# A change to a kernel

A Trainium2 kernel in raw Bass. Each change is traced through the code before it is run; then its result is given, and at the end why.

## The inputs

From the reference program:

~~~python
kernel_name = 'mk_early_fusion_d1_tok_img2048_r4_0b6e7c'
~~~

The reference program's inputs, by name, type and shape:

~~~text
x: float32 [8, 256, 64, 2]
txt: float32 [8, 128, 512]
L0_tok_log_dt: float32 [256]
L0_tok_B_ri: float32 [256, 64, 2]
L0_tok_inv_A_real: float32 [256, 64]
L0_tok_A_imag: float32 [256, 64]
L0_attn_Wq: float32 [512, 512]
L0_attn_Wk: float32 [128, 512]
L0_attn_Wv: float32 [128, 512]
L0_attn_Wo: float32 [512, 512]
L0_ffn_gate_w: float32 [64, 512]
L0_ffn_w_gate: float32 [64, 512, 352]
L0_ffn_w_up: float32 [64, 512, 352]
L0_ffn_w_down: float32 [64, 352, 512]
L0_ffn_sw_gate: float32 [512, 704]
L0_ffn_sw_up: float32 [512, 704]
L0_ffn_sw_down: float32 [704, 512]
~~~

## The kernel

This version passes the check below. Parts that the changes do not touch are left out, as marked.

~~~python
from contextlib import ExitStack
import numpy as np
import concourse.bass as bass
from concourse import mybir
F32 = mybir.dt.float32
F32R = mybir.dt.float32r
BF16 = mybir.dt.bfloat16
U32 = mybir.dt.uint32
ALU = mybir.AluOpType
ACT = mybir.ActivationFunctionType
AX = mybir.AxisListType
P = 128
# ... lines 13 to 29 left out
        self.KC, self.NT, self.SEQ, self.D, self.IS = D // P, SEQ // P, SEQ, D, IS
# ... lines 31 to 63 left out
class Late:
    def __init__(self, arena, KC, D, E, SEQ, CAP, I):
# ... lines 66 to 71 left out
        self.rows = part(arena, n, [3, D + E])
# ... lines 73 to 75 left out
        self.after = n
# ... lines 77 to 81 left out
def load_gate_up(sp, place, w_gate, w_up, p, done):
    for e in range(2):
        for g, w in enumerate((w_gate, w_up)):
            sp.dma_start(place[:, e, g], w[2 * p + e].rearrange("(p k) i -> p k i", p=P)).then_inc(done, 16)
def load_down(sp, place, w_down, p, done):
    I = w_down.shape[1]
    full = I // P
    for e in range(2):
        sp.dma_start(place[:, e, 0:full, :], w_down[2 * p + e][0:full * P, :].rearrange("(c p) d -> p c d", p=P))\
            .then_inc(done, 16)
        sp.dma_start(place[0:I - full * P, e, full, :], w_down[2 * p + e][full * P:I, :]).then_inc(done, 16)
def state_space_phase(nc, x, log_dt, B_ri, inv_A_real, A_imag, ident_in, h_dram, bulk, arena, late,
# ... lines 94 to 101 left out
    with ExitStack() as ctx:
# ... lines 103 to 106 left out
        def sem(name):
            return ctx.enter_context(nc.semaphore(name))
# ... lines 109 to 137 left out
        D = Wq.shape[1]
# ... lines 139 to 141 left out
        NW = len(weights)
        NX = NW - Wo.shape[0] // P
        rows = bulk[:, 0:NW * D].rearrange("p (n d) -> p n d", n=NW)
# ... lines 145 to 164 left out
        q_ready = sem("ss_q_ready")
# ... lines 166 to 182 left out
        def _(sp):
# ... lines 184 to 193 left out
            for n, (wm, o) in enumerate(weights):
                sp.dma_start(rows[:, n], wm[o * P:(o + 1) * P, :]).then_inc(w_loaded, 16)
# ... lines 196 to 210 left out
        def _(act):
# ... lines 212 to 215 left out
            nc.scalar.activation(minus_one, ident, ACT.Copy, scale=-1.0).then_inc(minus_ready, 1)
            def weights_low(n):
                act.wait_ge(w_left, n + 1)
                nc.scalar.activation(halves(n)[1], turned_bank(2), ACT.Copy).then_inc(w_lo_done, 1)
            for n in range(NW):
                act.wait_ge(w_turned, n + 1)
                nc.scalar.activation(halves(n)[0], turned_bank(n % 2), ACT.Copy).then_inc(w_hi_done, 1)
# ... lines 223 to 225 left out
            nc.scalar.activation(gwT[:], psK[:, NW % 2, 0:KC * NE].rearrange("p (k e) -> p k e", k=KC), ACT.Copy)\
# ... lines 227 to 230 left out
            nc.scalar.activation(minus_zi, Za[:, 1], ACT.Copy, scale=-1.0).then_inc(minus_zi_ready, 1)
# ... lines 232 to 236 left out
            def last_squares(q):
                hs = slice(q * QCH, (q + 1) * QCH)
# ... lines 239 to 243 left out
            for k in range(NCHUNK):
# ... lines 245 to 247 left out
                for s in range(2 if k < NCHUNK - 1 else 1):
                    nc.scalar.activation(out[:, k % 2, s].rearrange("p h b -> p (h b)"), result_bank(k, s), ACT.Copy)\
                        .then_inc(evacuated[s], 1)
                if k % 2 == 1 and k // 2 + 2 < HALF // QCH:
                    act.wait_ge(q_ready, k // 2 + 1)
                    last_squares(k // 2 + 2)
        @block.vector
        def _(dve):
# ... lines 256 to 330 left out
            def products(hs, old, new, z, count):
                nh = hs.stop - hs.start
                t = [bt[:, j * 2048:j * 2048 + nh * count].rearrange("p (h a) -> p h a", a=count) for j in range(2)]
                zb = [a[:, hs].rearrange("p (h a) -> p h a", a=1).to_broadcast([P, nh, count]) for a in z]
# ... lines 335 to 349 left out
            every = slice(0, HALF)
            for i in range(1, 4):
                n = 2 ** i
                m = link(sums(*products(every, slice(0, n), slice(n, 2 * n), power[i], n)))
            dve.sem_inc(q_half, 1)
            n = STEP // 4
            odd = products(every, slice(1, n, 2), slice(n + 1, 2 * n, 2), power[4], n // 2)
# ... lines 357 to 361 left out
            def basis(q):
                hs = slice(q * QCH, (q + 1) * QCH)
                n = STEP // 2
                wait(dve, q_ready, q)
                odd = products(hs, slice(1, n, 2), slice(n + 1, 2 * n, 2), power[5], n // 2)
                dve.wait_ge(q_squared, q + 2)
                even_powers(squares32[:, q % 2], hs, n)
                sums(*odd).then_inc(q_ready, 1)
            dve.wait_ge(w_turned, NW + 1)
            for k in range(NCHUNK):
                hs = slice(k * CHUNK, (k + 1) * CHUNK)
# ... lines 373 to 389 left out
        def _(pe):
# ... lines 391 to 403 left out
            def weights_left(n):
                pe.wait_ge(w_hi_done, n + 1)
                wait(pe, w_lo_done, n)
                for k in range(KC):
                    ks = slice(k * P, (k + 1) * P)
                    T.matmul(psK[:, 2, ks], rows[:, n, ks], ident, start=True, stop=False)
                    m = T.matmul(psK[:, 2, ks], minus_one, halves(n)[0][:, k, :], start=False, stop=True)
                m.then_inc(w_left, 1)
            for n in range(NW + 1):
                wait(pe, w_hi_done, n - 1)
                for k in range(KC):
                    ks = slice(k * P, (k + 1) * P)
                    if n < NW:
                        m = T.transpose(psK[:, n % 2, ks], rows[:, n, ks], ident)
# ... lines 418 to 424 left out
            for k in range(NCHUNK):
                pe.wait_ge(q_ready, k // 2 + 1)
# ... lines 427 to 430 left out
                for i in range(HPB):
                    for t in range(4):
                        for s in range(2):
                            half = slice(64 * s, 64 * s + 64)
# ... lines 435 to 440 left out
def shape_constants(B, SEQ, E, CAP):
    HD = 32
    NT = SEQ // P
    inv = (np.float32(1.0) / np.float32(10000.0) ** (np.arange(0, HD, 2, dtype=np.float32) / np.float32(HD))).astype(np.float32)
    f = np.arange(SEQ, dtype=np.float32)[:, None] * inv[None]
    emb = np.concatenate([f, f], axis=-1)
    sign = np.where(np.arange(HD) < HD // 2, -1.0, 1.0).astype(np.float32)
    tiles = lambda a: np.ascontiguousarray(a.reshape(NT, P, HD).transpose(1, 0, 2))
# ... lines 449 to 468 left out
def attention_phase(nc, h_dram, txt, tabs, WxT, WoT, gwT, acc, xrow, x2T_dram, slot_table, consts, bulk,
# ... lines 470 to 472 left out
    D = NA * STEP
    SEQ = S0 + txt.shape[1]
    NT = SEQ // P
    KC = D // P
    NH, NKV, HD = 16, 4, 32
    REP = NH // NKV
    NTILE = REP + 1
    E, TOPK, CAP = 64, 6, 64
    SPLIT = 3 * HD
    QR = SPLIT + 1
    NSLOT = E * CAP
    RING = 2 * REP
    EPS = 1e-5
    with ExitStack() as ctx:
        def sb(name, shape, dt=F32):
            return ctx.enter_context(nc.sbuf_tensor(name, shape, dt))
        def sem(name):
            return ctx.enter_context(nc.semaphore("at_" + name))
        ident = late.ident
        ones = sb("at_ones", [P, HD])
        upper = sb("at_upper", [P, 2, P], BF16)
        cos = sb("at_cos", [P, NT, HD])[:]
        sin = sb("at_sin", [P, NT, HD])[:]
# ... lines 496 to 510 left out
        r1 = part(arena, 10752, [NT, NTILE, P])
        r2 = part(arena, 12672, [2, NTILE, P])
        qhi = part(arena, 13952, [NTILE, SEQ], F32R)
        qlo = part(arena, 15872, [NTILE, SEQ], F32R)
        qb = part(late.arena, 7168, [REP, SEQ], BF16)
        kb = part(late.arena, 7936, [NKV, SEQ], BF16)
        vv = part(arena, 27008, [3, NT, NKV * HD])
        QT = part(arena, 17792, [NH + NKV, SEQ], F32R)[0:QR]
        maxes = sb("at_maxes", [P, 2, NT, HD])[:]
        mrow = sb("at_mrow", [P, 2, NT, HD])[:]
        PT = bulk[:].rearrange("p (r t q) -> p r t q", r=RING, t=NT)
        sT = part(arena, 28160, [SEQ])
        rcol = sb("at_rcol", [P, SEQ // HD])
        oT = part(arena, 25472, [NKV, SEQ])
        x2_rows = part(late.arena, 8704, [NT, D + E])
        x2_last = bulk[:, 7488:7488 + NT * (D + E)].rearrange("p (s d) -> p s d", s=NT)
        def x2_of(d):
            return x2_last if d == B - 1 else x2_rows
        x2T = sb("at_x2T", [P, KC, SEQ])
        lg = sb("at_lg", [P, NT, E])
        mx = sb("at_mx", [P, NT, 8])
        mi = sb("at_mi", [P, NT, 8], U32)
        mf = sb("at_mf", [P, NT, 8])
        nm = sb("at_nm", [P, NT])
        es = part(late.arena, late.after, [NT, E])
        ssum = sb("at_ssum", [P, NT])
        rsum = sb("at_rsum", [P, NT])
        iota = sb("at_iota", [P, E])
        slot0 = sb("at_slot0", [P, E])
        hot = sb("at_hot", [P, NT * TOPK, E], BF16)
        mask = sb("at_mask", [P, NT, E], BF16)
        base = sb("at_base", [P, E])
        pos = es
        over = lg[:]
        start = nc.sbuf_base
        hv = sb("at_hv", [P, NT * TOPK, E])
        threes = nc.alloc_sbuf_tensor_at("at_threes", [P, NT, TOPK // 2, E], BF16, offset=start)[:]
        sf = sb("at_sf", [P, NT * TOPK])
        si = sb("at_si", [P, 2, NT * TOPK], U32)
        tokf = sb("at_tokf", [P, NT])
        toki = sb("at_toki", [P, 2, NT], U32)
        upf = PT[:, 0, 0, 0:2 * P].rearrange("p (a t) -> p a t", a=2)
        ps = ctx.enter_context(nc.psum_tensor("at_ps", [P, 8, 512], F32))
        ident_ok = sem("ident_ok")
        consts_in, consts_ok, ones_ok, table_set = sem("consts_in"), sem("consts_ok"), sem("ones_ok"), sem("table_set")
        a_in, var_ready, rstd_ready, xn_ready = sem("a_in"), sem("var_ready"), sem("rstd_ready"), sem("xn_ready")
        x_turned, xhi_ready, xlo_ready = sem("x_turned"), sem("xhi_ready"), sem("xlo_ready")
        q_ready, kv_ready, rope_q, rope_k = sem("q_ready"), sem("kv_ready"), sem("rope_q"), sem("rope_k")
# ... lines 559 to 564 stand in the diff
        sums_done, pv_done = sem("sums_done"), sem("pv_done")
        divide_step, o_ready, ohi_ready, olo_ready = sem("divide_step"), sem("o_ready"), sem("ohi_ready"), sem("olo_ready")
        r_in, proj_done, h2_ready = sem("r_in"), sem("proj_done"), sem("h2_ready")
        var2_ready, rstd2_ready, x2_ready = sem("var2_ready"), sem("rstd2_ready"), sem("x2_ready")
        x2_turned, x2T_ready, logits_ready, lg_copied = sem("x2_turned"), sem("x2T_ready"), sem("logits_ready"), sem("lg_copied")
        gmax_ready, gexp_ready, mask_ready = sem("gmax_ready"), sem("gexp_ready"), sem("mask_ready")
        pos_ready, pos_read, place_ready = sem("pos_ready"), sem("pos_read"), sem("place_ready")
        slot_rows_ready, score_rows, slots_ready = sem("slot_rows_ready"), sem("score_rows"), sem("slots_ready")
        h2_stored, x2_stored, x2T_stored, scattered = sem("h2_stored"), sem("x2_stored"), sem("x2T_stored"), [sem(f"scattered{i}") for i in range(2)]
        stats_step, row_step, route_step = sem("stats_step"), sem("row_step"), sem("route_step")
        rstd_step, rstd_step2, slot_step = sem("rstd_step"), sem("rstd_step2"), sem("slot_step")
        w_staged = [sem(f"w_staged{i}") for i in range(3)]
        w_hi, w_lo = sem("w_hi"), sem("w_lo")
        scores_stored = sem("scores_stored")
        pads_in, table_in, carried = sem("pads_in"), sem("table_in"), sem("carried")
        x2_in, x2hi_ready, x2lo_ready = sem("x2_in"), sem("x2hi_ready"), sem("x2lo_ready")
        s_gate_done, s_up_done, s_down_done = sem("s_gate_done"), sem("s_up_done"), sem("s_down_done")
        s_silu_done, s_mult_done = sem("s_silu_done"), sem("s_mult_done")
        s_hi_done, s_lo_done, so_ready = sem("s_hi_done"), sem("s_lo_done"), sem("so_ready")
        block = ctx.enter_context(nc.Block())
        SC, SW = shared.SC, shared.SW
        w_gate, w_up, w_down, sw_gate, sw_up, sw_down = experts
        pair_gu, pair_d = pair_places(bulk, KC, w_gate.shape[2], (w_gate.shape[2] + P - 1) // P, D)
        def piece(n):
            if n < 2 * KC:
                g, k = n // KC, n % KC
                return shared.gu_raw[:, 1, g, k, :], shared.gu[:, 0, g, k, :], shared.gu[:, 1, g, k, :]
            c = n - 2 * KC
            return shared.d_raw[0:SW[c], 1, c, :], shared.d[0:SW[c], 0, c, :], shared.d[0:SW[c], 1, c, :]
        PIECES = 2 * KC + SC
        PIECE_SLOT = {5 + n: (n,) for n in range(8)}
        def gate_bank(i, c):
            return (5, 3)[(i + c) % 2]
        def out_bank(s):
            return (2, 5, 2)[s]
# ... lines 600 to 603 left out
        UNITS = NH * NT
        HALF_UNITS = UNITS // 2
# ... lines 606 to 626 left out
        STACK = 16 * (2 * 6 + P // HD)
        def unit(u):
            half, v = u // HALF_UNITS, u % HALF_UNITS
            return half, v // 2 % NT, v // (2 * NT), 2 * half + v % 2
        def raw_units(b, n):
            if b == 0 and n < REP:
                return 0, range(HALF_UNITS + PER_SLOT * n, HALF_UNITS + PER_SLOT * (n + 1))
            if -1 <= b < B - 1 and n >= RAW_FROM and (b >= 0 or n < RAW_FROM + REP):
                return b + 1, range(PER_SLOT * (n - RAW_FROM), PER_SLOT * (n - RAW_FROM + 1))
            return b + 1, ()
        def raw_bank(a, u):
            return (7, 4)[u % 2] if a == 0 and u >= HALF_UNITS else 5 + u % 2
        def flags(b):
            return tuple(0 <= b - k < B for k in range(-1, 4))
        ITERATIONS = range(-1, B)
        SCATTERS = NT * TOPK
        SCATTERED_LAST = 6
        @block.sync
        def _(sp):
            def rows_in(dst, b, done):
                for s in range(S0 // P):
                    sp.dma_start(dst[:, s, :].rearrange("p (a d) -> p a d", a=NA),
                                 h_dram[b, :, s * P:(s + 1) * P, :].rearrange("a p d -> p a d")).then_inc(done, 16)
                sp.dma_start(dst[:, S0 // P:NT, :], txt[b].rearrange("(s p) d -> p s d", p=P)).then_inc(done, 16)
            def stack(half):
                for g in (2 * half, 2 * half + 1):
                    rows = slice(HD * g, HD * (g + 1))
                    heads = slice(REP * g, REP * (g + 1))
                    for n, part in enumerate((qhi, qlo, qhi)):
                        sp.dma_start(QT[HD * n:HD * (n + 1), heads, :].bitcast(F32),
                                     part[rows, 0:REP, :].bitcast(F32)).then_inc(stacked[half], 16)
                    for n, part in enumerate((qhi, qhi, qlo)):
                        sp.dma_start(QT[HD * n:HD * (n + 1), NH + g, :].bitcast(F32),
                                     part[rows, REP, :].bitcast(F32)).then_inc(stacked[half], 16)
            def stack_max(half):
                heads = slice(half * NH // 2, (half + 1) * NH // 2)
                for j in range(P // HD):
# ... lines 664 to 670 stand in the diff
                    sp.dma_start(shared.gu_raw[:, 1, g], w.rearrange("(k p) i -> p k i", p=P)).then_inc(w_staged[g], 16)
                sp.wait_ge(x2T_stored, 16 * (B - 3))
                shared_rows_in(0)
            def shared_rows_in(i):
                wait(sp, s_up_done, SC * i)
                sp.dma_start(shared.x2_raw[:, 1], x2T_dram[i]).then_inc(x2_in, 16)
            def store_turned(d):
                sp.wait_ge(x2T_ready, KC * (d + 1))
                sp.dma_start(x2T_dram[d], x2T[:]).then_inc(x2T_stored, 16)
            def store_rows(d):
                sp.wait_ge(x2_ready, NT * (d + 1))
                sp.dma_start(xrow[d * SEQ:(d + 1) * SEQ, 0:D].rearrange("(s p) d -> p s d", p=P),
                             x2_of(d)[:, :, 0:D]).then_inc(x2_stored, 16)
            def store_scores(d):
                sp.wait_ge(score_rows, d + 1)
                sp.dma_start(xrow[d * SEQ:(d + 1) * SEQ, D:D + E].rearrange("(s p) d -> p s d", p=P),
                             x2_of(d)[:, :, D:D + E]).then_inc(scores_stored, 16)
            def store_sums(c):
                sp.wait_ge(h2_ready, NT * (c + 1))
                sp.dma_start(acc[c * SEQ:(c + 1) * SEQ, :].rearrange("(s p) d -> p s d", p=P), hr[:])\
                    .then_inc(h2_stored, 16)
            rows_in(xn, 0, a_in)
            sp.dma_start(ident, ident_in).then_inc(ident_ok, 16)
            for dst, src in ((cos, cos_in), (sin, sin_in), (upf, upper_in),
                             (tokf[:], tok_in), (iota[:], slot_in[0]), (slot0[:], slot_in[1])):
                sp.dma_start(dst, src).then_inc(consts_in, 16)
            sp.wait_ge(ones_ok, 1)
            sp.dma_start(xrow[B * SEQ:B * SEQ + CAP, :], x2_rows[0:CAP, 0, :]).then_inc(pads_in, 16)
            sp.dma_start(acc[B * SEQ:B * SEQ + CAP, :], x2_rows[0:CAP, 0, 0:D]).then_inc(pads_in, 16)
            for b in ITERATIONS:
                nxt, main, prev, prev2, prev3 = flags(b)
                a, c, d, e = b + 1, b - 1, b - 2, b - 3
                if main:
                    wait(sp, scores_ready, NH * b)
                    stack(1)
# ... lines 706 to 720 left out
                if prev3 and not nxt:
# ... lines 722 to 725 left out
                if prev3 and nxt:
# ... lines 727 to 729 left out
                if nxt:
                    sp.wait_ge(qhi_ready, NTILE * (a + 1))
                    sp.wait_ge(qlo_ready, NTILE * (a + 1))
# ... lines 733 to 762 left out
            for done in scattered:
                sp.wait_ge(done, 16 * SCATTERS * B // 2)
# ... lines 765 to 769 left out
            for done in (h2_stored, x2_stored, x2T_stored, scores_stored):
                sp.wait_ge(done, 16 * B)
        @block.tensor
        def _(pe):
            T = nc.tensor
            pe.wait_ge(ident_ok, 16)
            pe.wait_ge(ones_ok, 1)
            def product(out, xs, x_cols, ws, w_cols, steps=range(3 * KC)):
                for n in steps:
                    k, (xa, wa) = n // 3, ((0, 0), (0, 1), (1, 0))[n % 3]
                    m = T.matmul(out, xs[:, xa, k, x_cols], ws[:, wa, k, w_cols], start=(n == 0),
                                 stop=(n == 3 * KC - 1))
                return m
            def scores(b, h):
                if h in (0, NH // 2):
                    pe.wait_ge(stacked[2 * h // NH], STACK * (b + 1))
                wait(pe, probs_ready, NH * b + h)
                for kt in range(NT):
                    m = T.matmul(ps[:, kt, 0:SEQ], QT[:, NH + h // REP, kt * P:(kt + 1) * P], QT[:, h, :],
                                 start=True, stop=True)
                m.then_inc(scores_ready, 1)
            def values(G, q):
                if not 0 <= G < NKV * B:
                    return
                b, g = G // NKV, G % NKV
                kt, sums = q % NT, 1 - q // NT
                if q == 0:
                    pe.wait_ge(probs_ready, REP * (G + 1))
                    wait(pe, divide_step, DIVIDE_STEPS * (G - 1) + 1 if G else 0)
                    wait(pe, max_ready, 0 if G else UNITS)
                if q == NT:
                    pe.wait_ge(v_copied, NT * (b + 1))
                    wait(pe, o_ready, G)
                for j in range(REP):
                    w = ones[:, :] if sums else vv[:, b % 3, kt, HD * g:HD * (g + 1)]
                    m = T.matmul(ps[HD * j:HD * (j + 1), 3 + sums, 0:SEQ], w, PT[:, (REP * G + j) % RING, kt, :],
                                 start=(kt == 0), stop=(kt == NT - 1))
                if q == NT - 1:
                    m.then_inc(sums_done, 1)
                if q == 2 * NT - 1:
                    m.then_inc(pv_done, 1)
# ... lines 811 to 819 stand in the diff
            def turn_x(a, k):
                if k == 0:
                    pe.wait_ge(xn_ready, NT * (a + 1))
                    wait(pe, max_ready, HALF_UNITS if a == 1 else UNITS * a)
                if k >= 2:
                    pe.wait_ge(xlo_ready, KC * a + k - 1)
                for s in range(NT):
                    m = T.transpose(ps[:, 5 + k % 2, s * P:(s + 1) * P], xn[:, s, k * P:(k + 1) * P], ident)
                m.then_inc(x_turned, 1)
            def project_q(a, s):
                pe.wait_ge(xhi_ready, KC * (a + 1))
                pe.wait_ge(xlo_ready, KC * (a + 1))
                wait(pe, rope_q, NT * a + s)
                product(ps[:, 5, 0:NH * HD], xT, slice(s * P, (s + 1) * P), WxT, slice(0, NH * HD)).then_inc(q_ready, 1)
            def project_kv(a, s):
                wait(pe, rope_k, NT * a + s)
                wait(pe, v_copied, NT * a + s)
                product(ps[:, 6, 0:2 * NKV * HD], xT, slice(s * P, (s + 1) * P), WxT,
                        slice(NH * HD, (NH + 2 * NKV) * HD)).then_inc(kv_ready, 1)
            def turn_heads(a, i):
                r = (REP, 0, 1, 2, 3)[i]
                if i == 0:
                    pe.wait_ge(rope_q, NT * (a + 1))
                    pe.wait_ge(rope_add, NT * (a + 1))
                    pe.wait_ge(v_copied, NT * (a + 1))
                if i >= 3:
                    pe.wait_ge(qlo_ready, NTILE * a + i - 2)
                if i == 2:
                    wait(pe, lg_copied, a - 2)
                    wait(pe, max_ready, UNITS if a == 1 else 0)
                for s in range(NT):
                    m = T.transpose(ps[:, 5 + i % 3, s * P:(s + 1) * P], r1[:, s, r, :], ident)
                m.then_inc(heads_turned, 1)
            def project_out(c, i, bank=7):
                s, piece = i // 4, i % 4
# ... lines 855 to 865 left out
                m = product(ps[:, bank, :], oTs, slice(s * P, (s + 1) * P), WoT, slice(0, D),
# ... lines 867 to 932 left out
            for b in ITERATIONS:
                nxt, main, prev, prev2, prev3 = flags(b)
                a, c, d, e = b + 1, b - 1, b - 2, b - 3
                for n in range(NH):
                    G, steps = NKV * b + n // REP - 1, VALUE_STEPS[n % REP]
# ... lines 938 to 954 left out
                    if prev3 and n == 4:
# ... lines 956 to 991 left out
                turn_x2(B - 2, k, (7, 6))
            for i in range(4):
                project_out(B - 1, i, 0)
            logits(B - 2)
            for i in range(4, 12):
                project_out(B - 1, i, i // 4)
            shared_unit(0)
            places(B - 2)
            shared_unit(1)
            shared_unit(2)
            turn_x2(B - 1, 0, (0, 1))
            turn_x2(B - 1, 1, (0, 1))
            shared_unit(3)
            turn_x2(B - 1, 2, (0, 1))
            turn_x2(B - 1, 3, (0, 1))
            shared_unit(4)
            logits(B - 1, 0)
            for u in range(5, 9):
                shared_unit(u)
            places(B - 1)
            for u in range(9, SHARED_UNITS * EARLY):
                shared_unit(u)
        @block.scalar
        def _(act):
            A = nc.scalar
            act.wait_ge(ones_ok, 1)
            def normalised(a, s):
                act.wait_ge(rstd_ready, a + 1)
                A.activation(xn[:, s, :], xn[:, s, :], ACT.Identity, bias=shift[:, s:s + 1],
                             scale=rstd[:, s:s + 1]).then_inc(xn_ready, 1)
            def exponentials(b, n):
                N = NH * b + n
                if N >= RING:
                    act.wait_ge(pv_done, N // REP - 1)
                act.wait_ge(scores_ready, N + 1)
# ... lines 1027 to 1041 stand in the diff
                A.activation(x2T[:, k, :], ps[:, bank, 0:SEQ], ACT.Copy).then_inc(x2T_ready, 1)
            def logits_copied(d, bank=7):
                act.wait_ge(logits_ready, d + 1)
                wait(act, mask_ready, d)
                wait(act, slot_rows_ready, d)
                A.activation(lg[:], ps[:, bank, 0:NT * E].rearrange("p (s e) -> p s e", s=NT), ACT.Copy)\
                    .then_inc(lg_copied, 1)
            def gate_exponentials(d):
                act.wait_ge(gmax_ready, d + 1)
                wait(act, score_rows, d)
                for s in range(NT):
                    A.activation(es[:, s, :], lg[:, s, :], ACT.Exp, bias=nm[:, s:s + 1],
                                 accum_out=ssum[:, s:s + 1]).then_inc(gexp_ready, 1)
            def normalised2(d):
                act.wait_ge(rstd2_ready, d + 1)
                if d == B - 1:
                    act.wait_ge(pv_done, NKV * B)
                else:
                    act.wait_ge(pads_in, 32)
                    wait(act, x2_stored, 16 * d)
                for s in range(NT):
                    A.activation(x2_of(d)[:, s, 0:D], hr[:, s, :], ACT.Identity, bias=shift2[:, s:s + 1],
                                 scale=rstd2[:, s:s + 1]).then_inc(x2_ready, 1)
            def shared_rows_hi(i):
                act.wait_ge(x2_in, 16 * (i + 1))
                A.activation(shared.x2[:, 0], shared.x2_raw[:, 1], ACT.Copy).then_inc(x2hi_ready, 1)
            def silu_shared(i, c):
                n = SC * i + c
                act.wait_ge(s_gate_done, n + 1)
                wait(act, s_mult_done, n)
                A.activation(shared.sil[0:SW[c], :], ps[0:SW[c], gate_bank(i, c), 0:SEQ], ACT.Silu)\
                    .then_inc(s_silu_done, 1)
            def hi_shared(i, c):
                act.wait_ge(s_mult_done, SC * i + c + 1)
                if c == 0:
                    wait(act, s_down_done, NT * i)
                A.activation(shared.h[0:SW[c], 0, c, :], shared.sh[0:SW[c], c % 2, :], ACT.Copy).then_inc(s_hi_done, 1)
            def out_hi(G):
                act.wait_ge(o_ready, G + 1)
                wait(act, proj_done, NT * (G // NKV))
                A.activation(oTs[:, 0, G % NKV, :], oT[:, G % NKV, :], ACT.Copy).then_inc(ohi_ready, 1)
            def weights_hi(m):
                raw, hi, lo = piece(m)
                act.wait_ge(w_staged[min(m // KC, 2)], 16 * SC if m >= 2 * KC else 16)
                A.activation(hi, raw, ACT.Copy).then_inc(w_hi, 1)
            for s in range(NT):
                normalised(0, s)
            act.wait_ge(consts_in, 16 * 6)
            A.activation(upper[:], upf, ACT.Copy).then_inc(consts_ok, 1)
            for b in ITERATIONS:
                nxt, main, prev, prev2, prev3 = flags(b)
                a, c, d, e = b + 1, b - 1, b - 2, b - 3
                for n in range(NH):
                    if main:
                        exponentials(b, n)
                    if nxt and n - 1 in KV_SLOT:
                        s = KV_SLOT[n - 1]
                        act.wait_ge(kv_ready, NT * a + s + 1)
                        act.wait_ge(rope_k, NT * a + s + 1)
                        if s == 0:
                            wait(act, pv_done, NKV * (a - 2))
                        A.activation(vv[:, a % 3, s, :], ps[:, 6, P:2 * P], ACT.Copy).then_inc(v_copied, 1)
                    if nxt and n in BF16_SLOT:
                        bf16_heads(a, BF16_SLOT[n])
                    if nxt and n == 0:
                        for k in range(KC):
                            act.wait_ge(x_turned, KC * a + k + 1)
                            A.activation(xT[:, 0, k, :], ps[:, 5 + k % 2, 0:SEQ], ACT.Copy).then_inc(xhi_ready, 1)
                    if prev2 and n == (6 if nxt else 5):
                        logits_copied(d)
                    for k in (TURN_SLOT if nxt else LAST_TURN_SLOT).get(n, ()) if prev2 else ():
                        x2_copied(d, k)
                    for k in DIVIDED.get(n, ()):
                        if 0 <= NKV * b + k < NKV * B:
                            out_hi(NKV * b + k)
                    if nxt and n == 7:
                        for i in range(NTILE):
                            act.wait_ge(heads_turned, NTILE * a + i + 1)
                            if i == 0 and a >= 1:
# ... lines 1121 to 1129 stand in the diff
                    if prev2 and n == 1:
                        normalised2(d)
                    if nxt and a + 1 < B and n >= NH - NT:
                        normalised(a + 1, n - (NH - NT))
                    if b == B - 1:
                        for m in PIECE_SLOT.get(n, ()):
                            weights_hi(m)
                        if n == 14:
                            shared_rows_hi(0)
                        if n in LAST_DIVIDED:
                            out_hi(NKV * B + LAST_DIVIDED[n])
            normalised2(B - 2)
            out_hi(NKV * B - 2)
            x2_copied(B - 2, 0, 7)
            out_hi(NKV * B - 1)
            for k in range(1, KC):
                x2_copied(B - 2, k, (7, 6)[k % 2])
            logits_copied(B - 2)
            gate_exponentials(B - 2)
            for m in range(2 * KC, PIECES):
                weights_hi(m)
            normalised2(B - 1)
            silu_shared(0, 0)
            x2_copied(B - 1, 0, 0)
            x2_copied(B - 1, 1, 1)
            hi_shared(0, 0)
            silu_shared(0, 1)
            x2_copied(B - 1, 2, 0)
            x2_copied(B - 1, 3, 1)
            hi_shared(0, 1)
            logits_copied(B - 1, 0)
            silu_shared(0, 2)
            hi_shared(0, 2)
            gate_exponentials(B - 1)
# ... lines 1164 to 1173 left out
        def _(dve):
# ... lines 1175 to 1178 left out
            V.memset(kb, 0.0)
# ... lines 1180 to 1204 left out
            def rope(a, s, bank, heads, ready, used):
                half = HD // 2
                dve.wait_ge(ready, NT * a + s + 1)
                wait(dve, rope_add, NT * a + s - 1)
                if a >= 1:
                    dve.wait_ge(heads_turned, NTILE * a)
                x = ps[:, bank, 0:heads * HD].rearrange("p (g r d) -> p g r d", g=NKV, d=HD)
                tiles = slice(0, REP) if heads == NH else slice(REP, NTILE)
# ... lines 1213 to 1218 left out
                V.tensor_tensor(o1, x, table(cos, slice(0, HD)), ALU.mult)
                V.tensor_tensor(o2[:, :, :, 0:half], x[:, :, :, half:HD], table(sin, slice(0, half)), ALU.mult)
                V.tensor_tensor(o2[:, :, :, half:HD], x[:, :, :, 0:half], table(sin, slice(half, HD)), ALU.mult)\
                    .then_inc(used, 1)
            def q_lo(a, i):
                r = (REP, 0, 1, 2, 3)[i]
                dve.wait_ge(qhi_ready, NTILE * a + i + 1)
                V.tensor_tensor(qlo[:, r, :], ps[:, 5 + i % 3, 0:SEQ], qhi[:, r, :].bitcast(F32), ALU.subtract)\
                    .then_inc(qlo_ready, 1)
            def row_maximum(a, u):
                half, s, r, g = unit(u)
                dve.wait_ge(raw_scores, UNITS * a + u + 1)
                if u % HALF_UNITS == 0:
                    wait(dve, mrow_ready, 2 * (a - 1) + half + 1)
                h = REP * (g % 2) + r
                V.tensor_reduce(maxes[:, half, s, h:h + 1], ps[:, raw_bank(a, u), 0:SEQ], AX.X, ALU.max, negate=True)\
                    .then_inc(max_ready, 1)
            def max_row(a, half):
                dve.wait_ge(max_ready, UNITS * a + HALF_UNITS * (half + 1))
# ... lines 1238 to 1241 left out
            def invert_sums(G):
# ... lines 1243 to 1247 left out
                link(V.reciprocal(rcol[:], sT.rearrange("p (c w) -> p c w", w=HD)[:, :, 0]), divide_step)
                link(V.transpose(sT, rcol[:].rearrange("p (c w) -> p c w", w=1).to_broadcast([P, SEQ // HD, HD])),
# ... lines 1250 to 1330 left out
            for b in ITERATIONS:
                nxt, main, prev, prev2, prev3 = flags(b)
                a, c, d, e = b + 1, b - 1, b - 2, b - 3
                for n in range(NH):
# ... lines 1335 to 1337 left out
                    if n % REP == 0:
                        divide(NKV * b + n // REP - 2)
# ... lines 1340 to 1351 left out
                    if prev3 and nxt and n == 1:
                        routing(e, 4)
                    if prev3 and n == (6 if nxt else 5):
                        slots(e)
                    if nxt and n - 1 in KV_SLOT:
                        rope(a, KV_SLOT[n - 1], 6, NKV, kv_ready, rope_k)
                    if nxt and n - 1 in Q_SLOT:
                        rope(a, Q_SLOT[n - 1], 5, NH, q_ready, rope_q)
                    if nxt and n == 7:
                        for i in range(NTILE):
                            q_lo(a, i)
                    if prev3:
# ... lines 1364 to 1372 left out
                    if n % REP == REP - 2:
                        invert_sums(NKV * b + n // REP - 1)
                    for u in units[4:]:
                        row_maximum(of, u)
                    if nxt and n in (NH * 3 // 4 - 1, NH - 1) and (a > 0 or n < NH - 1):
                        max_row(a, (n - RAW_FROM) // REP)
                    if b == 0 and n == REP - 1:
# ... lines 1380 to 1427 left out
            lo_shared(0, 2)
            routing(B - 1, 5)
            mult_shared(0, 3)
            lo_shared(0, 3)
            routing(B - 1, 6)
            routing(B - 1, 7)
            for c in range(4, SC):
                mult_shared(0, c)
                lo_shared(0, c)
            slots(B - 1)
            for s in range(NT):
                out_shared(0, s)
                if s == 0:
                    shared_rows_lo(1)
            for i in range(1, EARLY):
                for c in range(SC):
                    mult_shared(i, c)
                    lo_shared(i, c)
                for s in range(NT):
                    out_shared(i, s)
                    if s == 0:
                        shared_rows_lo(i + 1)
        @block.gpsimd
        def _(pool):
            G = nc.gpsimd
            G.dma_start(slot_table, consts).then_inc(table_set, 16)
            pool.wait_ge(table_set, 16)
            pool.wait_ge(ones_ok, 1)
            def inverse_deviation(a):
                pool.wait_ge(var_ready, a + 1)
                G.tensor_tensor(rstd[:], ve[:], mhalf[:], ALU.pow).then_inc(rstd_step, 1)
                pool.wait_ge(rstd_step, a + 1)
                G.tensor_tensor(shift[:], shift[:], rstd[:], ALU.mult).then_inc(rstd_ready, 1)
            def rope_sum(a, s):
# ... lines 1462 to 1467 stand in the diff
                                ALU.subtract).then_inc(olo_ready, 1)
            def places(d):
                pool.wait_ge(place_ready, d + 1)
                G.tensor_tensor(pos, pos, wide(slot0), ALU.add).then_inc(slot_step, 1)
                pool.wait_ge(slot_step, 2 * d + 1)
                G.tensor_tensor(pos, pos, over, ALU.add).then_inc(slot_step, 1)
                pool.wait_ge(slot_step, 2 * d + 2)
                for s in range(NT):
                    ks = slice(s * TOPK, (s + 1) * TOPK)
                    ins = G.tensor_tensor(hv[:, ks, :], hot[:, ks, :], pos[:, s:s + 1, :].to_broadcast([P, TOPK, E]),
                                          ALU.mult)
                ins.then_inc(slot_rows_ready, 1)
            def inverse_deviation2(d):
                pool.wait_ge(var2_ready, d + 1)
                G.tensor_tensor(rstd2[:], ve2[:], mhalf[:], ALU.pow).then_inc(rstd_step2, 1)
                pool.wait_ge(rstd_step2, d + 1)
                G.tensor_tensor(shift2[:], shift2[:], rstd2[:], ALU.mult).then_inc(rstd2_ready, 1)
            def scatter(e, first, last):
                pool.wait_ge(slots_ready, e + 1)
                for m in range(first, last):
                    G.indirect_dma_start(slot_table, bass.IndirectOffsetOnAxis(ap=si[:, e % 2, m:m + 1], axis=0),
                                         toki[:, e % 2, m // TOPK:m // TOPK + 1], None, bounds_check=NSLOT - 1,
                                         oob_is_err=False, compute_op=ALU.bypass).then_inc(scattered[e % 2], 16)
            def add_shared(i):
                pool.wait_ge(so_ready, NT * (i + 1))
                pool.wait_ge(h2_stored, 16 * (B - 1))
                for half in range(2):
                    cols = slice(half * D // 2, (half + 1) * D // 2)
                    wait(pool, added[half], 16 * i)
                    G.dma_start(acc[i * SEQ:(i + 1) * SEQ, cols].rearrange("(s p) d -> p s d", p=P),
                                shared.so[:, :, cols], accum_op=ALU.add).then_inc(added[half], 16)
            inverse_deviation(0)
            for b in ITERATIONS:
                nxt, main, prev, prev2, prev3 = flags(b)
                a, c, d, e = b + 1, b - 1, b - 2, b - 3
                for n in range(NH):
                    for k in DIVIDED.get(n, ()):
                        if 0 <= NKV * b + k < NKV * B:
# ... lines 1506 to 1511 stand in the diff
                        places(e)
                    if prev2 and not nxt and n == 8:
                        places(d)
                    if prev2 and n == 0:
                        inverse_deviation2(d)
                    if prev3 and b < B - 1 and n >= RAW_FROM:
                        first = SCATTERS * (n - RAW_FROM) // (NH - RAW_FROM)
                        last = SCATTERS * (n - RAW_FROM + 1) // (NH - RAW_FROM)
                        for m in range(first, last):
                            pool.wait_ge(max_ready, UNITS * a + 1 + UNITS * m // SCATTERS)
                            scatter(e, m, m + 1)
                    if b == B - 1 and 6 <= n < 12:
                        scatter(e, 3 * (n - 6), 3 * (n - 5))
                    if b == B - 1 and n == 12:
                        inverse_deviation2(B - 2)
                    if b == B - 1 and n in LAST_DIVIDED:
                        out_lo(NKV * B + LAST_DIVIDED[n])
                    if b == B - 1 and n in LAST_SCATTERS:
                        scatter(d, *LAST_SCATTERS[n])
            out_lo(NKV * B - 2)
            out_lo(NKV * B - 1)
            scatter(B - 3, SCATTERED_LAST, SCATTERS)
            inverse_deviation2(B - 1)
            places(B - 2)
            scatter(B - 2, 0, SCATTERS // 2)
            places(B - 1)
            scatter(B - 2, SCATTERS // 2, SCATTERS)
            scatter(B - 1, 0, SCATTERS // 2)
            add_shared(0)
            scatter(B - 1, SCATTERS // 2, SCATTERS)
            pool.wait_ge(x2_stored, 16 * B)
            pool.wait_ge(scores_stored, 16 * B)
            wait_apart(pool, table_in, 32, carried)
            for p in range(2):
                G.indirect_dma_start(late.rows[:, p, :], None, xrow,
# ... lines 1547 to 1552 left out
def experts_phase(nc, acc, xrow, x2T_dram, slot_table, w_gate, w_up, w_down, bulk, shared, staged, added,
                  late, rows_in, staged1):
    E, D, I = w_gate.shape
# ... lines 1556 to 1558 left out
    NT = SEQ // P
# ... lines 1560 to 1565 left out
    UNITS = SHARED_UNITS * (NSEQ - EARLY)
# ... lines 1567 to 1583 left out
    with ExitStack() as ctx:
        def sb(name, shape, dt=F32):
            return ctx.enter_context(nc.sbuf_tensor(name, shape, dt))
        def sem(name):
            return ctx.enter_context(nc.semaphore(name))
        ident, gather_all, scatter_all, xg = late.ident, late.gather, late.scatter, late.rows
# ... lines 1590 to 1709 left out
        def _(act):
            A = nc.scalar
            def split_x2(i):
                act.wait_ge(x2_in, 16 * (i - EARLY))
                A.activation(shared.x2[:, 0], shared.x2_raw[:, 1], ACT.Copy).then_inc(x2hi_ready, 1)
            def after_unit(u):
# ... lines 1716 to 1718 left out
                if step < 2 * SC and g == 0:
                    act.wait_ge(s_gate_done, n + 1)
                    wait(act, s_mult_done, n)
                    A.activation(shared.sil[0:SW[c], :], ps[0:SW[c], gate_bank(c), 0:SEQ], ACT.Silu)\
                        .then_inc(s_silu_done, 1)
                if step < 2 * SC and g == 1:
# ... lines 1725 to 1727 left out
                    A.activation(shared.h[0:SW[c], 0, c, :], shared.sh[0:SW[c], c % 2, :], ACT.Copy)\
# ... lines 1729 to 1733 left out
            for p in range(PAIRS):
# ... lines 1735 to 1738 left out
                A.activation(sil[:], ps[:, 1, 0:I], ACT.Silu).then_inc(silu_done, 1)
# ... lines 1740 to 1745 left out
                A.activation(y[:, p % 2, 0, :], ps[0:CAP, 4, :], ACT.Copy).then_inc(ya_ready, 1)
# ... lines 1747 to 1821 left out
        def _(pool):
            G = nc.gpsimd
            def add_pair(p):
                for e in range(2):
                    for half in range(2):
                        cols = slice(half * D // 2, (half + 1) * D // 2)
# ... lines 1828 to 1831 left out
            def add_shared(i):
                wait(pool, so_ready, NT * (i - EARLY + 1))
                for half in range(2):
                    cols = slice(half * D // 2, (half + 1) * D // 2)
# ... lines 1836 to 1858 left out
def build(nc, a, out):
# ... lines 1860 to 1871 left out
    with ExitStack() as outer:
        bulk = outer.enter_context(nc.sbuf_tensor("bulk", [P, 2 * 4 * (SEQ // P) * SEQ], F32))
        start = nc.sbuf_base
        assert start % 32 == 0
        arena = Arena(nc, "arena", outer.enter_context(nc.sbuf_tensor("arena", [P, ARENA], F32)), start)
        start = nc.sbuf_base
        assert start % 32 == 0
        late = Late(Arena(nc, "late", outer.enter_context(nc.sbuf_tensor("late", [P, LATE], F32)), start),
# ... lines 1880 to 1899 left out
def kernel(**inputs):
# ... lines 1901 to 1905 left out
    D = inputs["txt"].shape[2]
# ... lines 1907 to 1916 left out
~~~

## The check

Each version is built for the chip and then run in the instruction-level simulator with its race detector on. The run must end, and the outputs must be finite and agree with the reference within bounds. A version can fail by a data race, a semaphore race, a deadlock, NaN or inf, wrong values, a read of memory that it has not written, or a refusal by the build. The simulator fills memory that was never written with NaN and refuses most reads of bytes that still belong to an earlier tile.

## Change 1, to the kernel above

~~~diff
--- before.py
+++ after.py
@@ -559,6 +559,7 @@
         rope_add, v_copied = sem("rope_add"), sem("v_copied")
         heads_turned, qhi_ready, qlo_ready, qb_ready = sem("heads_turned"), sem("qhi_ready"), sem("qlo_ready"), sem("qb_ready")
         stacked = [sem(f"stacked{i}") for i in range(2)]
+        kb_ready = sem("kb_ready")
         raw_scores, max_ready = sem("raw_scores"), sem("max_ready")
         mrow_ready = sem("mrow_ready")
         scores_ready, probs_ready = sem("scores_ready"), sem("probs_ready")
@@ -664,7 +665,7 @@
                     sp.dma_start(QT[SPLIT:QR, heads, :].rearrange("p h (s j q) -> p h s j q", s=NT, q=HD)[:, :, :, j, :]
                                  .bitcast(F32), mrow[HD * j:HD * j + NH // 2, half, :, :]).then_inc(stacked[half], 16)
             def load_shared_weights():
-                for done, count in ((q_ready, NT), (kv_ready, NT), (heads_turned, NTILE), (qb_ready, NTILE),
+                for done, count in ((q_ready, NT), (kv_ready, NT), (heads_turned, NTILE), (qb_ready, REP), (kb_ready, NKV),
                                     (stacked[0], STACK), (stacked[1], STACK)):
                     sp.wait_ge(done, count * B)
                 for g, w in enumerate((sw_gate, sw_up)):
@@ -811,9 +812,10 @@
             def raw(a, u):
                 half, s, r, g = unit(u)
                 if u % (2 * NT) == 0 and half == 0:
-                    pe.wait_ge(qb_ready, NTILE * a + 2 + r)
+                    pe.wait_ge(qb_ready, REP * a + 1 + r)
                 if u < 2:
-                    pe.wait_ge(qlo_ready, NTILE * (a + 1))
+                    pe.wait_ge(kb_ready, NKV * (a + 1))
+                    pe.wait_ge(qlo_ready, NTILE * a + 4 + u)
                 wait(pe, max_ready, UNITS * a + u - 1)
                 T.matmul(ps[:, raw_bank(a, u), 0:SEQ], qb[:, r, s * P:(s + 1) * P], kb[:, g, :],
                          start=True, stop=True).then_inc(raw_scores, 1)
@@ -1027,15 +1029,9 @@
                 A.activation(PT[:, N % RING, :, :], ps[:, 0:NT, 0:SEQ], ACT.Exp, scale=float(HD) ** -0.5)\
                     .then_inc(probs_ready, 1)
             def bf16_heads(a, i):
-                r = (REP, 0, 1, 2, 3)[i]
+                r = i - 1
                 act.wait_ge(qhi_ready, NTILE * a + i + 1)
-                if r < REP:
-                    A.activation(qb[:, r, :], qhi[:, r, :].bitcast(F32), ACT.Copy).then_inc(qb_ready, 1)
-                    return
-                for g in range(NKV):
-                    rows = slice(HD * g, HD * (g + 1))
-                    m = A.activation(kb[rows, g, :], qhi[rows, REP, :].bitcast(F32), ACT.Copy)
-                m.then_inc(qb_ready, 1)
+                A.activation(qb[:, r, :], qhi[:, r, :].bitcast(F32), ACT.Copy).then_inc(qb_ready, 1)
             def x2_copied(d, k, bank=7):
                 act.wait_ge(x2_turned, KC * d + k + 1)
                 wait(act, x2T_stored, 16 * d)
@@ -1121,9 +1117,8 @@
                                 act.wait_ge(stacked[1], STACK * a)
                             A.activation(qhi[:, (REP, 0, 1, 2, 3)[i], :], ps[:, 5 + i % 3, 0:SEQ], ACT.Copy)\
                                 .then_inc(qhi_ready, 1)
-                            if i in (1, 2):
-                                bf16_heads(a, i - 1)
-                    if prev3 and n == (2 if nxt else 1):
+                        bf16_heads(a, 1)
+                    if prev3 and n == (3 if nxt else 1):
                         gate_exponentials(e)
                     if prev2 and not nxt and n == 6:
                         gate_exponentials(d)
@@ -1462,6 +1457,12 @@
                 pool.wait_ge(rope_q, NT * a + s + 1)
                 pool.wait_ge(rope_k, NT * a + s + 1)
                 G.tensor_tensor(r1[:, s], r1[:, s], r2[:, s % 2], ALU.add).then_inc(rope_add, 1)
+            def bf16_keys(a):
+                pool.wait_ge(qhi_ready, NTILE * a + 1)
+                for g in range(NKV):
+                    rows = slice(HD * g, HD * (g + 1))
+                    G.tensor_copy(kb[rows, g, :], qhi[rows, REP, :].bitcast(F32)).then_inc(kb_ready, 1)
+                pool.wait_ge(kb_ready, NKV * (a + 1))
             def out_lo(N):
                 pool.wait_ge(ohi_ready, N + 1)
                 G.tensor_tensor(oTs[:, 1, N % NKV, :], oT[:, N % NKV, :], oTs[:, 0, N % NKV, :].bitcast(F32),
@@ -1506,6 +1507,8 @@
                             out_lo(NKV * b + k)
                     if nxt and n - 1 in KV_SLOT:
                         rope_sum(a, KV_SLOT[n - 1])
+                    if nxt and n == 7:
+                        bf16_keys(a)
                     if nxt and a + 1 < B and n == 7:
                         inverse_deviation(a + 1)
                     if prev3 and n == 4:
~~~

### Trace

1. The diff, hunk by hunk.
 - 559: new semaphore `kb_ready`.
 - 664: SP's `load_shared_weights` waits `qb_ready` REP*B and `kb_ready` NKV*B, instead of `qb_ready` NTILE*B.
 - 811: `raw` changes its `qb_ready` threshold, waits on `kb_ready`, and waits on `qlo_ready` NTILE*a+4+u for u = 0, 1 (PSUM banks 5 and 6).
 - 1027: `bf16_heads` writes only `qb`, with r = i-1.
 - 1121: ACT at n == 7 makes one `bf16_heads(a, 1)` after five `qhi` copies. `gate_exponentials(e)` moves from n = 2 to n = 3 under `nxt`.
 - 1462 and 1506: Pool gets `bf16_keys(a)` at n == 7, reading `qhi[rows, REP]` and writing `kb[rows, g]`.

2. Semaphore supply. The attention names shown come to about 85 before this one, against 256 in the core. One more fits as far as the printed lists show.

3. Does `qb_ready` still add up? Before, n == 7 called i = 0 and 1, and the total had to be NTILE = 5, so `BF16_SLOT` supplies i = 2, 3, 4; its text is left out, but the old total fixes it. Now i = 1 at n == 7 gives r = 0, and i = 2, 3, 4 give r = 1, 2, 3. That is 4 per a. `raw` at u = 0 waits 4a+1 (r = 0), and at u = 2*NT waits 4a+2 (r = 1); r = 3 waits 4a+4. The old (REP,0,1,2,3)[i] equals i-1 for i >= 1. `bf16_heads(a,1)` waits `qhi_ready` 5a+2, which ACT's own second copy reaches. The thresholds match the writers.

4. `kb_ready`: four increments per a, all from Pool. PE waits 4(a+1) at u < 2, so a = 0 needs 4 and a = 1 needs 8. Pool waits for the same 4(a+1) before leaving `bf16_keys`, so no increment of a later a can fill an earlier count. Each wait is met only by all four copies, in whatever order they complete. SP's 4*B is reached after a = B-1, at b = B-2.

5. Legality of the copy. `qhi` is F32R, bitcast to F32, in SBUF; `kb` is BF16 in SBUF. Rows start at 0, 32, 64, 96 on both sides, with 32 partitions and SEQ elements. No PSUM operand is involved, and the Trainium skill's GPSIMD reference lists `tensor_copy` on that engine. Input and output have the same partitions. Values are cast to bf16 as before.

6. Do Pool's copies read written data? `pool.wait_ge(qhi_ready, NTILE * a + 1)` follows ACT's i = 0 copy, whose tile is (REP,...)[0] = REP. That is the key tile. Off-diagonal rows of `kb` keep the zeros of `V.memset(kb, 0.0)`. Is the memset before Pool's write? Pool waits `ones_ok`, and its copy also stands behind DVE's rope work (`rope_q` to `rope_add` to `heads_turned` to `qhi_ready`), far behind the memset on DVE's queue. The old ACT writer had the same chain.

7. Can Pool overwrite `kb` while PE still reads for a-1? For a = 1, the second half of raw(0, ...) falls at b = 0, n = 0..3, and ACT consumes turn_heads(1, ...) at n = 7. The PE lines that place it are left out. `turn_heads` needs x from `turn_x(1, 0)`, and at i == 2 it waits `max_ready` UNITS, which comes after i = 0. For the i = 0 edge PE order serves: raw units at n < REP issue before the head transposes. The TensorE page says matmuls start and complete in program order, so `heads_turned` carries the reads. For a >= 2, `turn_x` waits `max_ready` UNITS*a, which proves that every raw matmul has ended. ACT's old write to `kb` waited on `qhi_ready` 5a+1, the identical edge, so nothing was lost.

8. Can ACT's next `qhi[:, REP]` write overtake Pool's read? This was formerly one engine and now is two. ACT at a+1 waits `heads_turned` NTILE*(a+1)+1. PE issues those transposes after raw(a, 0), which has waited `pe.wait_ge(kb_ready, NKV * (a + 1))`. Pool read before `kb_ready`, so the order reaches ACT. At the end, SP's overlay loads wait on `kb_ready` explicitly. Both paths close.

9. PSUM with the looser `qlo_ready`. Transposes use 5+i%3: i = 0..4 give 5, 6, 7, 5, 6. The last reader of bank 5 is `q_lo(a, 3)`, which raises `qlo_ready` to 5a+4; ACT's copy i = 3 comes before it through `qhi_ready`. u = 0 uses bank 5 and waits 5a+4. u = 1 uses bank 6, last read by i = 4, and waits 5a+5. u = 2 reuses bank 5 and waits `max_ready` for one maximum. The banks are exact.

10. Does Pool's new wait at n == 7 close a cycle? It needs ACT's i = 0 copy, hence PE's transposes, hence `rope_add`. `rope_sum` stands above `bf16_keys` in the loop body, and so does `out_lo`, whose ACT partner `out_hi` stands above ACT's n == 7 block. `inverse_deviation(a + 1)` comes behind it, and its consumer `normalised` is at n >= NH - NT. PE's raw work is issued after the transposes. No cycle appears here.

11. `gate_exponentials(e)` one slot later. It reads `lg` and writes `es` and `ssum`. ACT's next write of `lg`, `logits_copied(d)`, is at n == 6, still after it. Its waits `gmax_ready` and `score_rows` are unchanged, and Pool's `places(e)` at n = 4 waits `place_ready`.

12. Could DVE stand on `gexp_ready` while ACT, before reaching the call at n = 3, needs DVE? ACT needs `scores_ready` 16b+4 and `pv_done` 4b-1. PE's values for G = 4b-1 wait on `divide_step` raised at n = 14 of b-1, and on `o_ready` 4b-1 from DVE's `divide` at n = 0. These come before any n = 2 routing. A rope of DVE at n = 3 would matter if 2 is in `KV_SLOT` and routing waits for the exponentials at n = 2. The routing stages, their slots and `KV_SLOT` are left out, so this is the one place not closed. The printed lines show no cycle.

13. Weighing. Counts, banks and both new cross-engine hazards on `qhi` and `kb` are ordered. The riskiest new access is Pool's read of `qhi[rows, REP]` against ACT's next write, closed by PE's `kb_ready` wait followed by `heads_turned`. A deadlock over the later gate exponentials remains only as an unseen possibility. The forecast is that the version passes.

Verdict before the run: it passes the check (chance of passing: 81 in 100).

### Result

The version failed with a data race.

~~~text
RaceCondition: Serialization hazard (Pool instruction with Q7 core 2 reading SBUF partitions 32-47 then Pool instruction with Q7 core 0 reading SBUF partitions 32-47): the earlier instruction completes at semaphore $191 >= 288 and engine Pool has only waited for $191 >= 0 when the current instruction issues; two Q7 cores both reading, or both writing, the same 16 SBUF partitions at the same time can corrupt data and hang the Pool engine (seen on trn2 hardware). Make the Pool engine wait for the earlier instruction's completion before it issues the current one.
Earlier instruction:
I-10300 :  PL DMACopy out=[dt.uint32@slot_table_set:[[1, 4096], [1, 1]]] in=[dt.uint32@at_toki_set+2:[[6, 128], [1, 1]], dt.uint32@at_si_set+17:[[36, 128], [1, 1]], R[Pool_val_4095_10298]] queue=qPoolDynamic mode=Copy oob_is_err=False cce_op=AluOpType.bypass single_packet=False ant_dge_precooked=False  update:S[at_scattered0]+=16
Current instruction:
I-10332 :  PL TensorCopy out=[dt.bfloat16@late_view13_1744_set+49536:[[1536, 32], [1, 384]]] in=[dt.float32@arena_view21_1741_set+62976:[[1920, 32], [1, 384]]]  update:S[at_kb_ready]++1
~~~

## Trying a fix

The earlier instruction is `scatter(0, 17, 18)` on Pool: `at_si_set+17`, `at_toki_set+2`, complete at `scattered[0]` 288 = 16 * 18. It reads all partitions, so core 2 serves 32-47. The current one is `bf16_keys(5)` with g = 1: 62976 = 32 * 1920 + 1536. Its operand starts at partition 32, so core 0 serves 32-47. The scatters of e = 0 are issued at b = 3, the copy at b = 4, n == 7, and Pool never waited on `scattered[0]`. The new `G.tensor_copy(kb[rows, g, :], ...)` set this off. One repair is to let Pool wait for every earlier scatter before the copies. At a these end with e = a - 5. One wait in `bf16_keys` keeps the copies on Pool; e = a - 6 was waited for one iteration earlier.

~~~diff
--- before.py
+++ after.py
@@ -1460,4 +1460,6 @@
             def bf16_keys(a):
                 pool.wait_ge(qhi_ready, NTILE * a + 1)
+                if a >= 5:
+                    pool.wait_ge(scattered[(a - 5) % 2], 16 * SCATTERS * ((a - 5) // 2 + 1))
                 for g in range(NKV):
                     rows = slice(HD * g, HD * (g + 1))
~~~

At a = 5 the wait is `scattered[0]` 288, at a = 6 `scattered[1]` 288, at a = 7 `scattered[0]` 576. Each count holds exactly the scatters issued so far on that semaphore, so all must have landed, and later increments follow the wait. Nothing issued after it is needed, so no cycle arises. The four copies use disjoint partitions, and `kb_ready` guards what follows. The remaining risk is another unordered Pool operand in a later iteration, though iterations up to a = 4 raised none. Chance of passing: 86 in 100.

The patched version passed the check.

The run confirms that the wait for the scatters of e = a - 5 removes the message and that nothing deadlocks; the patched version was not run on a chip. The patch cures the fault and keeps the key copies on Pool. It gives up any overlap of those copies with unfinished scatters, also at g = 0, whose operand starts at partition 0 and needs no such wait.

## Why change 1 failed

The deciding rule comes from the message: two Q7 cores must not both read, or both write, the same 16 partitions at once, and cores count from the operand's start partition. Before the change ACT made these copies, so no Pool compute operand in them started away from partition 0. Such an overlap is a real trn2 hazard that can corrupt data and hang Pool.

The trace in hindsight. Step 5 closed legality with "Rows start at 0, 32, 64, 96 on both sides, with 32 partitions". It never asked which Q7 core serves those rows. Step 10 visited Pool's neighbours only for a wait cycle, and step 13 weighed "both new cross-engine hazards", leaving out hazards inside Pool.

In the failing version the printed `scatter` increments `scattered[e % 2]`, and none of Pool's printed waits names that semaphore. The trailing `pool.wait_ge(kb_ready, NKV * (a + 1))` protects later Pool work, and nothing equivalent covered the earlier scatters. The Trainium skill's GPSIMD reference warns that consecutive Pool instructions are no barrier between cores, which pointed to this place.

The thresholds of steps 3 and 4 and the banks of step 9 hold. Step 12 left the move of `gate_exponentials` to n = 3 open as a possible deadlock. The patched version keeps that call and passed in the simulator.

To carry over. When a compute instruction moves to Pool with operands starting at a partition other than 0, map each Q7 core from that start. Then look at the Pool instructions before and after it, indirect DMAs included. Where two different cores both read, or both write, the same 16 partitions, Pool must have waited, directly or through another engine, for the earlier instruction's completion, or have executed an explicit plain drain, before it issues the later one.
